# A change to a kernel

A Trainium2 kernel in raw Bass. Each change is traced through the code before it is run; then its result is given, and at the end why.

## The inputs

From the reference program:

~~~python
kernel_name = 'mk_gnn_preln_d1_gnn_r8_00ccca'
_drawn_inputs = setup_inputs
def setup_inputs(seed: int=0):
    np.random.seed(seed)
    _w = jnp.asarray
    def _rec_inputs():
        import jax
        import jax.numpy as jnp
        _gk = jax.random.key(seed)
        x = -0.0003713 + 1 * jax.random.normal(jax.random.fold_in(_gk, 1), (6250, 256), jnp.float32)
        _s = jax.random.randint(jax.random.fold_in(_gk, 2), (50000,), 0, 6250, jnp.int32)
        _d = jax.random.randint(jax.random.fold_in(_gk, 3), (50000,), 0, 6250, jnp.int32)
        _loop = jnp.arange(6250, dtype=jnp.int32)
        src = jnp.concatenate([_s, _d, _loop])
        dst = jnp.concatenate([_d, _s, _loop])
        _o = jnp.argsort(dst, stable=True)
        src = src[_o]
        dst = dst[_o]
        edge_attr_64 = -9.77346e-05 + 0.999888 * jax.random.normal(jax.random.fold_in(_gk, 12), (106250, 64), jnp.float32)
        return (x, src, dst, edge_attr_64)
    x, src, dst, edge_attr_64 = _rec_inputs()
    def _L0_gnn_setup():
        import jax, jax.numpy as jnp
        import numpy as np
        ALPHA = 0.2
        key = jax.random.key(seed)
        ks = jax.random.split(key, 6)
        N, E, F_IN, F_OUT, E_DIM = (6250, 100000, 256, 256, 64)
        h = jax.random.normal(ks[0], (N, F_IN), dtype=jnp.float32)
        e_feat = jax.random.normal(ks[1], (E, E_DIM), dtype=jnp.float32)
        W = jax.random.normal(ks[2], (F_OUT, F_IN), dtype=jnp.float32) * (1.0 / np.sqrt(F_IN))
        A = jax.random.normal(ks[3], (1, 2 * F_OUT + E_DIM), dtype=jnp.float32) * 0.05
        src = jax.random.randint(ks[4], (E,), 0, N, dtype=jnp.int32)
        dst = jax.random.randint(ks[5], (E,), 0, N, dtype=jnp.int32)
        return {'h': h, 'e_feat': e_feat, 'W': W, 'A': A, 'src': src, 'dst': dst}
    _L0_gnn_all = _L0_gnn_setup()
    _L0_gnn_in = {k: v for k, v in _L0_gnn_all.items() if k in ('W', 'A')}
    del _L0_gnn_all
    return {'x': x, 'src': src, 'dst': dst, 'edge_attr_64': edge_attr_64, 'L0_gnn_W': _L0_gnn_in['W'], 'L0_gnn_A': _L0_gnn_in['A']}
def setup_inputs(seed=0):
    import zlib
    import numpy as np
    out = dict(_drawn_inputs(seed))
    spreads = {}
    factors = {}
    for name, (base, spread) in spreads.items():
        noise = np.random.default_rng([zlib.crc32(name.encode()), seed]).standard_normal(out[name].shape)
        drawn = base * np.exp(spread * noise) if base else spread * noise
        out[name] = jnp.asarray(drawn.astype(out[name].dtype))
    for name, factor in factors.items():
        out[name] = (out[name] * factor).astype(out[name].dtype)
    return out
~~~

## The kernel

This version passes the check below. Parts that the changes do not touch are left out, as marked.

~~~python
from contextlib import ExitStack
import concourse.bass as bass
from concourse import mybir
from concourse.alu_op_type import AluOpType as ALU
ACT = mybir.ActivationFunctionType
F32 = mybir.dt.float32
BF16 = mybir.dt.bfloat16
I32 = mybir.dt.int32
I16 = mybir.dt.int16
AX = mybir.AxisListType
SLOPE = 0.2
EPS = 1e-5
BIG = 2.0 ** 100
TINY = 1e-30
UNROLL = 4
HALO = 64
SHARED = 6
PAD_NODE = 10 ** 6
def on_row(table, index_column):
    return dict(in_=table, in_offset=bass.IndirectOffsetOnAxis(ap=index_column, axis=0), out_offset=None)
class Step:
    def __init__(self, c, i=None):
        self.c, self.i = c, i
    def times(self, m, add=0):
        rest = m * self.c + add
        if self.i is None:
            return rest
        assert rest >= 0, "a wait's value stays above zero"
        return UNROLL * m * self.i + rest
    def turns(self, n, d=0):
        rest = (self.c + d) // n
        return rest if self.i is None else UNROLL // n * self.i + rest
    def plus(self, d):
        return Step(self.c + d, self.i)
def wait(engine, semaphore, value):
    if not isinstance(value, int) or value > 0:
        engine.wait_ge(semaphore, value)
def gnn_kernel(nc, x, src, dst, edge_attr, W, A, out):
    N, F = x.shape
    E, FE = edge_attr.shape
    WN = CH = 125
    NW, NC = N // WN, E // CH
    assert N == NW * WN and E == NC * CH and F == 256
    KF = F // 128
    ONE, S, ROW = F, F + 1, F + 2
    NT, GRP = 10, 5
    NS = NW // NT
    NP, ON_PE = 3, 6
    ON_DVE = NT - ON_PE
    NH = 3
    FRONT_P = 112
    assert ON_PE == 2 * NP
    ST = F + 3
    G = NC // NW
    NB = NW + 1
    FRONT = 192
    PADDED = FRONT + CH * (NB * G - 2) + CH + HALO
    BACK = PADDED - FRONT - E
    BACK_ROWS = next(r for r in (16, 15, 14, 13, 12, 11, 10, 9, 8) if BACK % r == 0 and BACK // r + FRONT // 16 <= 256)
    EP = E // CH
# ... lines 61 to 63 left out
    RB = NC // 10
    RB_P = RB // 16 * 16
    dst_pad = nc.dram_tensor("dst_pad", (PADDED,), I32).ap()
    dst16_pad = nc.dram_tensor("dst16_pad", (NB * G * CH,), I16).ap()
    r_pad = nc.dram_tensor("r_pad", (PADDED,), F32).ap()
    table = nc.dram_tensor("node_table", (N, ROW), F32).ap()
    state = nc.dram_tensor("node_state", (N, ST), F32).ap()
    with ExitStack() as top:
        def sb(name, shape, dt, where=top):
            return where.enter_context(nc.sbuf_tensor(name, shape, dt))
        def ps(name, shape, where=top):
            return where.enter_context(nc.psum_tensor(name, shape, F32))
        def sem(name, where=top):
            return where.enter_context(nc.semaphore(name))
        x_all = sb("x_all", [WN, NW, F], F32)
# ... lines 79 to 85 left out
        ae_bc = sb("ae_bc", [WN, FE], F32)
        WT = sb("WT", [128, KF, F], F32)
        ident = sb("ident", [128, 128], F32)
        with ExitStack() as ctx:
# ... lines 90 to 174 left out
            def steps(engine, one):
                for k in range(NS):
                    one(Step(k))
            with nc.Block() as block:
                @block.sync
                def _(sp):
                    def load(k):
                        for j in range(2):
                            t = NT * k + GRP * j
                            done = x_in[k % 2][j]
                            wait(sp, done, 32 * (k // 2))
                            for p, n in ((0, FRONT_P), (FRONT_P, WN - FRONT_P)):
                                sp.dma_start(x_all[p:p + n, t:t + GRP, :], x_tiles[p:p + n, t:t + GRP, :]).then_inc(done, 16)
# ... lines 188 to 239 left out
                    def one(k):
                        h = k.c % NH
                        for j, (t0, t1, ready, value) in enumerate((
                                (0, ON_PE, s_kept, k.times(1, 1)),
                                (ON_PE, NT, dots_made, k.times(2 * ON_DVE, 2 * ON_DVE)))):
                            if k.c == NS - 1 and ready is s_kept:
                                continue
                            wait(pool, ready, value)
                            pool.dma_start(table_tiles[:, bass.ds(k.times(NT, t0), t1 - t0), :],
                                           hs[:, h, t0:t1, :]).then_inc(table_out[h][j], 16)
# ... lines 250 to 283 left out
                    def turn(k, q):
                        wait(pe, h_made, k.times(NT, 2 * q + 2))
                        for t in range(2):
                            for f in range(KF):
                                at = WN * (KF * t + f)
                                mm = nc.tensor.transpose(turn_ps[:, q, at:at + WN],
                                                         hs[:, k.c % NH, 2 * q + t, 128 * f:128 * f + 128],
                                                         ident[0:WN, 0:WN])
                        mm.then_inc(h_turned, 1)
                    def dots(k, q):
                        wait(pe, hT_kept, k.times(NP, q + 1))
                        if q == 0:
                            wait(pe, dots_free, k.times(1, 1))
                        for t in range(2):
                            for f in range(KF):
                                mm = nc.tensor.matmul(dots_ps[:, 2 * q + t, :], hT[:, q, t, f, :], uv_col[:, f, :],
                                                      start=(f == 0), stop=(f == KF - 1))
                        if q == NP - 1:
                            mm.then_inc(dots_done, 1)
                    pe.wait_ge(uv_kept, 1)
                    def turn_rows():
                        pe.wait_ge(wt_kept, 1)
                        pe.wait_ge(uv_bc_kept, 1)
                        for q in range(4):
                            pe.wait_ge(rows_cast[q // 2], 1)
                            for b in range(5):
                                mm = nc.tensor.transpose(turned_rows[q][0:CH, RB * b:RB * b + RB],
                                                         rows_f[:, q // 2, 5 * (q % 2) + b, :], ident[0:RB, 0:RB])
                            mm.then_inc(rows_turned, 1)
                    def one(k):
                        turn(k, 0)
                        turn(k, 1)
                        dots(k, 0)
                        turn(k, 2)
                        dots(k, 1)
                        dots(k, 2)
# ... lines 320 to 326 left out
                def _(act):
# ... lines 328 to 333 left out
                    def root(k):
                        wait(act, var_made, k.times(1, 1))
                        nc.scalar.activation(nt["std"][:], nt["var"][:], ACT.Sqrt).then_inc(std_made, 1)
                    def relu(k, j):
                        h = k.c % 2
                        if j == 0:
                            wait(act, shift_made, k.times(1, 1))
                            for part in range(2):
                                wait(act, table_out[k.c % NH][part], 16 * (k.c // NH))
                        nc.scalar.activation(hs[:, k.c % NH, j, 0:F], x_all[:, bass.ds(k.times(NT, j), 1), :]
                                             .rearrange("p a f -> p (a f)"), ACT.Relu,
                                             bias=shift[:, h, j:j + 1], scale=rstd[:, h, j:j + 1]).then_inc(h_made, 1)
                    def move(k, q):
                        wait(act, h_turned, k.times(NP, q + 1))
                        nc.scalar.copy(hT[:, q].rearrange("p t f n -> p (t f n)"),
                                       turn_ps[:, q, 0:2 * KF * WN]).then_inc(hT_kept, 1)
# ... lines 350 to 373 left out
                    act.wait_ge(wt_turned, 1)
                    nc.scalar.copy(WT[:].rearrange("p a f -> p (a f)"), wt_ps[:]).then_inc(wt_kept, 1)
                    act.sem_inc(dots_free, 1)
                    steps(act, one)
# ... lines 378 to 382 left out
                def _(dve):
                    links = 9
                    def dot(k, j, s):
                        if s == 0:
                            wait(dve, h_made, k.times(NT, ON_PE + j + 1))
                        if 2 * j + s >= 2:
                            wait(dve, dots_made, k.times(2 * ON_DVE, 2 * j + s - 1))
                        kept = dots[:, j:j + 1] if s else hs[:, k.c % NH, ON_PE + j, S:S + 1]
                        nc.vector.tensor_tensor_reduce(junk[:, s, :], hs[:, k.c % NH, ON_PE + j, 0:F], uv_bc[:, s, :],
                                                       1.0, 0.0, ALU.mult, ALU.add, kept).then_inc(dots_made, 1)
                    def edges():
                        dve.wait_ge(rows_kept, 1)
# ... lines 395 to 410 left out
                        for n, (m, a) in enumerate(((-1, -WN), (-1, 0), (1, 1 - WN), (1, 1 - 2 * WN), (-1, 0), (-1, 1))):
                            nc.vector.tensor_scalar(bad[:, n:n + 1], low[:, n:n + 1], float(m), float(a), ALU.mult,
                                                    ALU.add).then_inc(lows, 1)
                        dve.wait_ge(lows, 12)
                        nc.vector.tensor_reduce(bad[:, 6:7], bad[:, 0:6], AX.X, ALU.max).then_inc(bads, 3)
                    def normal(k, dots_of=None):
                        def between(n):
                            if dots_of is not None:
                                dot(dots_of, n // 2, n % 2)
                        h = k.c % 2
                        for j in range(NT):
                            if j % GRP == 0:
                                wait(dve, x_in[h][j // GRP], 32 * k.turns(2, 2))
                            nc.vector.bn_stats(stats[:, j, :], x_all[:, bass.ds(k.times(NT, j), 1), :]
                                               .rearrange("p a f -> p (a f)")).then_inc(stat_done, 1)
                        wait(dve, stat_done, k.times(NT, NT))
                        n = [0]
                        def link(ins):
                            ins().then_inc(chain, 1)
                            n[0] += 1
                            return n[0]
                        def reads(link_number):
                            wait(dve, chain, k.times(links, link_number))
# ... lines 434 to 443 left out
                        nc.vector.tensor_scalar(nt["var"][:], nt["sq_all"][:], 1.0 / F, EPS, ALU.mult,
                                                ALU.add).then_inc(var_made, 1)
                        between(0)
                        between(1)
# ... lines 448 to 462 left out
                        nc.vector.scalar_tensor_tensor(out=shift[:, h], in0=nt["sum"][:], scalar=-0.5,
                                                       in1=rstd[:, h], op0=ALU.mult,
                                                       op1=ALU.mult).then_inc(shift_made, 1)
                        assert n[0] == links
                    nc.vector.memset(line[96:CH, EP:EP + HALO], PAD_NODE).then_inc(line_set, 1)
                    nc.vector.memset(hs[:, :, :, ONE], 1.0).then_inc(hs_set, 1)
                    nc.vector.memset(ones[:], 1.0).then_inc(ones_made, 1)
# ... lines 470 to 477 left out
                    def one(k):
                        wait(dve, dots_moved, k.times(1, 1))
                        if k.c + 1 < NS:
                            normal(k.plus(1), k)
                        for n in range(6 if k.c + 1 < NS else 0, 2 * ON_DVE):
                            dot(k, n // 2, n % 2)
                        wait(dve, dots_made, k.times(2 * ON_DVE, 2 * ON_DVE))
                        nc.vector.tensor_copy(d_all[:, bass.ds(k.times(NT, ON_PE), ON_DVE)],
                                              dots[:]).then_inc(dots_moved, 1)
# ... lines 487 to 495 left out
                    dve.wait_ge(bads, 4)
                    nc.vector.tensor_scalar(flag[:], bad_row[:, 0:1], 0.0, None, ALU.is_gt).then_inc(bads, 1)
                    high, mid, low_part = (d3[:, 1:NW + 1, k] for k in range(3))
                    for n, ins in enumerate((
# ... lines 500 to 509 left out
def sorted_path(nc, g):
    x_all, d3, node_id, iota, ae_bc, WT, ident = (g[k] for k in (
        "x_all", "d3", "node_id", "iota", "ae_bc", "WT", "ident"))
    src_all, rel_all, flag = (g[k] for k in ("src_all", "rel_all", "flag"))
    table, dst_pad, dst16_pad, r_pad = (g[k] for k in ("table", "dst_pad", "dst16_pad", "r_pad"))
    FRONT_P = g["FRONT_P"]
    edge_attr, out = (g[k] for k in ("edge_attr", "out"))
    WN, CH, NW, NC, NB, G, F, FE, KF, ROW, S, FRONT = (g[k] for k in (
        "WN", "CH", "NW", "NC", "NB", "G", "F", "FE", "KF", "ROW", "S", "FRONT"))
    GE = G * CH
    WIDE = CH + 2 * HALO
    LEFT, RIGHT = SHARED + 1, SHARED - 1
    chunk_list = ([(-1, G - RIGHT + b) for b in range(RIGHT)] + [(0, b) for b in range(G)]
                  + [(1, b) for b in range(LEFT)])
    PER_WINDOW = len(chunk_list)
    parts = [range(0, 6), range(6, 12), range(12, 17), range(17, 22), range(22, PER_WINDOW)]
    EARLY = 4
    assert RIGHT + G == 22
    def in_window(w, n):
        kb, b = chunk_list[n]
        if w.i is not None:
            return True
        return 0 <= G * (w.c + kb) - 1 + b < NC
    with ExitStack() as ctx:
        def sb(name, shape, dt):
            return ctx.enter_context(nc.sbuf_tensor(name, shape, dt))
        def ps(name, shape):
            return ctx.enter_context(nc.psum_tensor(name, shape, F32))
        def sem(name):
            return ctx.enter_context(nc.semaphore(name))
        FULL = 128
        rows = sb("gathered_rows", [FULL, UNROLL, G, ROW], F32)
        index = sb("index", [FULL, UNROLL, G], I32)
        ef = sb("ef", [CH, 2, G, FE], F32)
        ef_a = sb("ef_a", [CH, G, FE], F32)
# ... lines 545 to 552 left out
        fall = sb("fall", [G, WIDE - 1], F32)
        cut = sb("cut", [G, 2, WIDE - 1], F32)
        r_wide = sb("r_wide", [G, 2, WIDE], F32)
        fwd = sb("fwd", [G, WIDE], F32)
        bwd = sb("bwd", [G, WIDE], F32)
        top = sb("top", [G, CH], F32)
        both = sb("both", [CH, 2, G], F32)
        leaky = sb("leaky", [CH, 2, G], F32)
        below = sb("below", [CH, G], F32)
        ex = sb("ex", [CH, 2, G], F32)
        rel = sb("rel", [CH, 2, G], F32)
        wts = sb("wts", [CH, PER_WINDOW, WN], F32)
        den = sb("den", [WN, 2], F32)
        agg = sb("agg", [WN, F], F32)
        aggT = sb("aggT", [128, KF, WN], F32)
        o = sb("o", [WN, 2, F], F32)
        acc = ps("acc", [WN, 2, 512])
        z_ps = ps("z_ps", [WN, F])
        aggT_ps = ps("aggT_ps", [128, KF, WN])
        d_ps = ps("d_ps", [CH, 2, 512])
        r_ps = ps("r_ps", [G, CH])
        both_ps = ps("both_ps", [CH, 2, G])
        loaded = [sem(f"loaded{h}") for h in range(2)]
        prepared = sem("prepared")
        index_made = sem("index_made")
        index_cleared = sem("index_cleared")
        gathered = [sem(f"gathered{s}") for s in range(UNROLL)]
        slot_free = sem("slot_free")
        ef_a_made = sem("ef_a_made")
        ee_made = sem("ee_made")
        r_made = sem("r_made")
        r_turned = sem("r_turned")
        r_row_made = sem("r_row_made")
        r_out = [sem(f"r_out{h}") for h in range(2)]
        r_wide_in = [sem(f"r_wide_in{h}") for h in range(2)]
        is_dst_made = sem("is_dst_made")
        d_summed = sem("d_summed")
        d_kept = sem("d_kept")
        fall_made = sem("fall_made")
        scanned = sem("scanned")
        top_made = sem("top_made")
        both_turned = sem("both_turned")
        both_made = sem("both_made")
# ... lines 596 to 604 left out
        aggT_kept = sem("aggT_kept")
        z_made = sem("z_made")
        o_made = sem("o_made")
        stored = [sem(f"stored{h}") for h in range(2)]
        pool_at = sem("pool_at")
        pe_at = sem("pe_at")
        def steps(engine, one):
            turns = (NW - 2) // UNROLL - 1
            for c in range(UNROLL):
                one(Step(c))
            with engine.Fori(0, turns) as i:
                for c in range(UNROLL):
                    one(Step(UNROLL + c, i))
            for c in range(UNROLL + UNROLL * turns, NW + 2):
                one(Step(c))
        def has(k, d, n):
            return k.i is not None or 0 <= k.c + d < n
        def if_sorted(engine, body):
            bad = engine.value_load(flag[0:1, 0:1], min_val=0, max_val=1)
            with engine.If(bad == 0):
                body()
            with engine.Else():
                engine.nop()
        with nc.Block() as block:
            @block.sync
            def _(sp):
                def load(k):
                    h = k.c % 2
                    edges = k.times(GE)
                    wait(sp, prepared, k.times(1, -1))
                    if has(k, 0, NW):
                        for p, n in ((0, FRONT_P), (FRONT_P, CH - FRONT_P)):
                            sp.dma_start(ef[p:p + n, h], edge_attr[bass.ds(edges, GE), :].rearrange(
                                "(g p) c -> p g c", p=CH)[p:p + n]).then_inc(loaded[h], 16)
                    sp.dma_start(dst_bc[:, h], dst16_pad[bass.ds(edges, GE)].partition_broadcast(128)
                                 ).then_inc(loaded[h], 16)
                    sp.dma_start(dst_wide[:, h], wide_rows(dst_pad, k)).then_inc(loaded[h], 16)
                def wide_rows(padded, k):
                    at = padded[bass.ds(k.times(GE, FRONT - CH - HALO), (G - 1) * CH + WIDE)]
                    return bass.AP(tensor=at.tensor, offset=at.offset, ap=[[CH, G], [1, WIDE]])
                def one(k):
# ... lines 646 to 648 left out
                    if has(k, 0, NB):
                        wait(sp, both_turned, k.times(1, -1))
                        wait(sp, r_out[h], 16 * k.turns(2, 2) if has(k, 0, NW) else 0)
                        if not has(k, 0, NW):
                            sp.wait_ge(r_out[1 - h], 16 * k.turns(2, 1))
                        sp.dma_start(r_wide[:, h], wide_rows(r_pad, k)).then_inc(r_wide_in[h], 16)
                    if has(k, -2, NW):
                        w = k.plus(-2)
                        wait(sp, o_made, k.times(1, -1))
                        for p, n in ((0, FRONT_P), (FRONT_P, WN - FRONT_P)):
                            sp.dma_start(out[bass.ds(w.times(WN, p), n), :], o[p:p + n, h]).then_inc(stored[h], 16)
                def body():
                    load(Step(0))
                    load(Step(1))
                    steps(sp, one)
                    sp.wait_ge(stored[0], 32 * ((NW + 1) // 2))
                    sp.wait_ge(stored[1], 32 * (NW // 2))
                if_sorted(sp, body)
            @block.gpsimd
            def _(pool):
                def one(k):
                    s = k.c % UNROLL
                    if not has(k, 0, NW):
                        return
                    wait(pool, slot_free, k.times(1, 1))
                    wait(pool, index_made, k.times(1, 1))
                    pool.sem_inc(pool_at, 1)
                    for j in range(G):
                        pool.indirect_dma_start(out=rows[:, s, j, :],
                                                **on_row(table, index[:, s, j:j + 1])).then_inc(gathered[s], 16)
                def body():
                    nc.gpsimd.memset(index[:], 0).then_inc(index_cleared, 1)
                    pool.sem_inc(slot_free, UNROLL)
                    steps(pool, one)
                if_sorted(pool, body)
            @block.tensor
            def _(pe):
                def targets(k):
# ... lines 687 to 690 left out
                    for b in here:
# ... lines 692 to 697 left out
                        for n, (one_hot, w) in enumerate(hot):
                            mm = nc.tensor.matmul(d_ps[:, h, 3 * b:3 * b + 3], one_hot, d3_now[:, h, w, :],
                                                  start=(n == 0), stop=(n == len(hot) - 1))
                    mm.then_inc(d_summed, 1)
                def sums(w, part):
                    mine = [n for n in parts[part] if in_window(w, n)]
                    if mine:
                        wait(pe, wts_made, w.times(5, part))
                    first = next(n for n in range(PER_WINDOW) if in_window(w, n))
                    last = max(n for n in range(PER_WINDOW) if in_window(w, n))
                    for n in mine:
                        kb, b = chunk_list[n]
                        chunk = G * (w.c + kb) - 1 + b
                        mm = nc.tensor.matmul(acc[:, w.c % 2, 0:F + 1], wts[:, n, :],
                                              rows[0:CH, chunk // G % UNROLL, chunk % G, 0:F + 1],
                                              start=(n == first), stop=(n == last))
                    if mine:
                        mm.then_inc(wts_used, 1)
                    if part == 0 and mine:
                        pe.wait_ge(wts_used, w.times(5, 0))
                        pe.sem_inc(slot_free, 1)
                def one(k):
                    w = k.plus(-1)
                    if has(k, 0, NW):
                        wait(pe, r_made, k.times(1, 1))
                        wait(pe, r_row_made, k.times(1))
                        nc.tensor.transpose(r_ps[:], r[:, k.c % 2, :], ident[0:CH, 0:CH]).then_inc(r_turned, 1)
                    if has(k, -1, NW):
                        wait(pe, agg_made, k.times(1, -2))
                        sums(w, 0)
                    if has(k, -2, NW):
                        wait(pe, agg_made, k.times(1, -1))
                        wait(pe, aggT_kept, k.times(1, -2))
                        for c in range(KF):
                            mm = nc.tensor.transpose(aggT_ps[:, c, :], agg[:, 128 * c:128 * c + 128],
                                                     ident[0:WN, 0:WN])
                        mm.then_inc(agg_turned, 1)
                    if has(k, -1, NW):
                        sums(w, 1)
                    if has(k, -2, NW):
                        wait(pe, aggT_kept, k.times(1, -1))
                        wait(pe, o_made, k.times(1, -2))
                        for c in range(KF):
                            mm = nc.tensor.matmul(z_ps[:], aggT[:, c, :], WT[:, c, :], start=(c == 0),
                                                  stop=(c == KF - 1))
                        mm.then_inc(z_made, 1)
                    if has(k, 1, NB):
                        targets(k.plus(1))
                    late = 2 if k.i is not None or k.c < NB - 2 else 3
                    if has(k, -1, NW) and late == 3:
                        sums(w, 2)
                    if has(k, 0, NB):
                        wait(pe, top_made, k.times(1, 1))
                        wait(pe, both_made, k.times(1))
                        pe.sem_inc(pe_at, 1)
                        nc.tensor.transpose(both_ps[:, 0, :], r_wide[:, k.c % 2, HALO:HALO + CH], ident[0:G, 0:G])
                        nc.tensor.transpose(both_ps[:, 1, :], top[:], ident[0:G, 0:G]).then_inc(both_turned, 1)
                    if has(k, -1, NW):
                        for part in range(late, 5):
                            sums(w, part)
                def body():
                    targets(Step(0))
                    steps(pe, one)
                if_sorted(pe, body)
            @block.scalar
            def _(act):
                def indices(k):
                    nc.scalar.copy(index[0:CH, k.c % UNROLL, :], src_all[:, bass.ds(k.times(G), G)]).then_inc(index_made, 1)
                def one(k):
                    h = k.c % 2
                    if has(k, 2, NW):
                        indices(k.plus(2))
                    if has(k, 0, NW):
                        wait(act, r_turned, k.times(1, 1))
                        wait(act, r_out[h], 16 * k.turns(2))
                        nc.scalar.copy(r_row[:, h, :], r_ps[:]).then_inc(r_row_made, 1)
                        wait(act, r_row_made, k.times(1, 1))
                        act.dma_start(r_pad[bass.ds(k.times(GE, FRONT), GE)].rearrange("(g p) -> g p", p=CH),
                                      r_row[:, h, :]).then_inc(r_out[h], 16)
                    if has(k, -2, NW):
# ... lines 778 to 780 left out
                        wait(act, agg_turned, k.times(1, -1))
                        wait(act, z_made, k.times(1, -2))
                        nc.scalar.copy(aggT[:].rearrange("p k n -> p (k n)"),
                                       aggT_ps[:].rearrange("p k n -> p (k n)")).then_inc(aggT_kept, 1)
# ... lines 785 to 787 left out
                def body():
                    act.wait_ge(index_cleared, 1)
                    indices(Step(0))
                    indices(Step(1))
                    steps(act, one)
                if_sorted(act, body)
            @block.vector
            def _(dve):
                def prepare(k):
                    h = k.c % 2
                    n_loads = 4
                    if has(k, 0, NW):
                        dve.wait_ge(loaded[h], 16 * n_loads * k.turns(2, 2) if k.i is None
                                    else 16 * n_loads * k.turns(2, 2))
                    else:
                        dve.wait_ge(loaded[h], 16 * (n_loads * k.turns(2) + 2))
                    wait(dve, d_summed, k.times(1))
                    for to, of, w in ((slice(0, GE), slice(0, GE), 1),
                                      (slice(GE, GE + LEFT * CH), slice(0, LEFT * CH), 0),
                                      (slice(GE + LEFT * CH, None), slice(GE - RIGHT * CH, GE), 2)):
                        nc.vector.tensor_scalar(is_dst[:, to], dst_bc[0:WN, h, of],
                                                node_id[:, bass.ds(k.times(1, w), 1)], None, ALU.is_equal)
                    nc.vector.tensor_copy(d3_now[:, h], d3[:, bass.ds(k.times(1), 3), :]).then_inc(is_dst_made, 1)
                    wait(dve, fall_made, k.times(2))
                    nc.vector.tensor_tensor(fall[:], dst_wide[:, h, 0:WIDE - 1], dst_wide[:, h, 1:WIDE],
                                            ALU.subtract).then_inc(fall_made, 1)
                    if has(k, 0, NW):
                        nc.vector.tensor_tensor(ef_a[:], ef[:, h], ae_bc[:].unsqueeze(1).broadcast_to([CH, G, FE]),
                                                ALU.mult).then_inc(ef_a_made, 1)
                    dve.wait_ge(fall_made, k.times(2, 1))
                    nc.vector.tensor_scalar(cut[:, h, :], fall[:], BIG, None, ALU.mult).then_inc(fall_made, 1)
                    if has(k, 0, NW):
                        dve.wait_ge(ef_a_made, k.times(1, 1))
                        nc.vector.tensor_reduce(ee[:, h, :], ef_a[:], AX.X, ALU.add).then_inc(ee_made, 1)
                    dve.wait_ge(fall_made, k.times(2, 2))
                    dve.sem_inc(prepared, 1)
                def weights(w, part):
                    mine = [n for n in parts[part] if in_window(w, n)]
                    if not mine:
                        return
                    wait(dve, wts_used, w.times(5, part - 5) if w.i is not None or w.c else 0)
                    for n in mine:
                        kb, b = chunk_list[n]
                        h = (w.c + kb) % 2
                        at = WN * (1 - kb)
                        ins = nc.vector.tensor_scalar(wts[:, n, :], iota[:, at:at + WN], rel[:, h, b:b + 1],
                                                      ex[:, h, b:b + 1], ALU.is_equal, ALU.mult)
                    ins.then_inc(wts_made, 1)
                def one(k):
                    h = k.c % 2
                    if has(k, 0, NW):
                        s = k.c % UNROLL
                        dve.wait_ge(gathered[s], 16 * G * k.turns(UNROLL, UNROLL))
                        dve.wait_ge(ee_made, k.times(1, 1))
                        nc.vector.tensor_tensor(r[:, h, :], rows[0:CH, s, :, S], ee[:, h, :], ALU.add).then_inc(r_made, 1)
                    if has(k, -2, NW):
                        dve.wait_ge(wts_used, k.times(5, -6))
                        nc.vector.tensor_scalar(den[:, 0:1], acc[:, h, F:F + 1], TINY, None, ALU.max).then_inc(den_made, 1)
                        dve.wait_ge(den_made, k.times(2, -3))
                        nc.vector.reciprocal(den[:, 1:2], den[:, 0:1]).then_inc(den_made, 1)
                    if has(k, 1, NB):
                        prepare(k.plus(1))
                    if has(k, 0, NB):
                        dve.wait_ge(d_summed, k.times(1, 1))
                        nc.vector.tensor_reduce(d_dst[:], d_ps[:, h, 0:3 * G].rearrange("p (g c) -> p g c", c=3), AX.X, ALU.add).then_inc(d_kept, 1)
                        wait(dve, wts_made, k.times(5, -2))
                        nc.vector.tensor_copy(rel[:, h, :], rel_all[:, bass.ds(k.times(G), G)]).then_inc(rel_kept, 1)
                    if has(k, -2, NW):
                        dve.wait_ge(z_made, k.times(1, -1))
                        wait(dve, stored[h], 32 * k.turns(2, -2))
                        nc.vector.tensor_tensor(o[:, h, :], z_ps[:], x_all[:, bass.ds(k.times(1, -2), 1), :]
                                                .rearrange("p a f -> p (a f)"), ALU.add).then_inc(o_made, 1)
                    if has(k, 0, NB):
                        dve.wait_ge(r_wide_in[h], 16 * k.turns(2, 2))
                        nc.vector.tensor_tensor_scan(fwd[:, 1:HALO + CH], cut[:, h, 0:HALO + CH - 1],
                                                     r_wide[:, h, 1:HALO + CH], -BIG, ALU.add, ALU.max)
                        nc.vector.tensor_tensor_scan(bwd[:, WIDE - 2:HALO - 1:-1], cut[:, h, WIDE - 2:HALO - 1:-1],
                                                     r_wide[:, h, WIDE - 2:HALO - 1:-1], -BIG, ALU.add,
                                                     ALU.max).then_inc(scanned, 1)
                        dve.wait_ge(scanned, k.times(1, 1))
                        nc.vector.tensor_tensor(top[:], fwd[:, HALO:HALO + CH], bwd[:, HALO:HALO + CH],
                                                ALU.max).then_inc(top_made, 1)
                        dve.wait_ge(both_turned, k.times(1, 1))
                        dve.wait_ge(d_kept, k.times(1, 1))
                        nc.vector.tensor_tensor(both[:], both_ps[:], d_dst[:].unsqueeze(1).broadcast_to([CH, 2, G]),
                                                ALU.add).then_inc(both_made, 1)
                        dve.wait_ge(both_made, k.times(1, 1))
                        nc.vector.scalar_tensor_tensor(out=leaky[:], in0=both[:], scalar=SLOPE, in1=both[:],
                                                       op0=ALU.mult, op1=ALU.max).then_inc(leaky_made, 1)
                        dve.wait_ge(leaky_made, k.times(1, 1))
                        nc.vector.tensor_tensor(below[:], leaky[:, 0], leaky[:, 1], ALU.subtract).then_inc(below_made, 1)
                        dve.wait_ge(ex_made, k.times(1, 1))
                        dve.wait_ge(rel_kept, k.times(1, 1))
                    if has(k, -1, NW):
                        weights(k.plus(-1), EARLY)
                    if has(k, 0, NW):
                        for part in range(EARLY):
                            weights(k, part)
                def body():
                    prepare(Step(0))
                    steps(dve, one)
                if_sorted(dve, body)
def general_path(nc, g):
    x_all, d_all, ae_bc, WT, ident, flag = (g[k] for k in ("x_all", "d_all", "ae_bc", "WT", "ident", "flag"))
    table, state, src, dst, edge_attr, out = (g[k] for k in ("table", "state", "src", "dst", "edge_attr", "out"))
    S, WN, CH, NW, NC, F, FE, KF, ROW, ST, N = (g[k] for k in ("S", "WN", "CH", "NW", "NC", "F", "FE", "KF", "ROW", "ST", "N"))
    DEN, MAX, DCOL = F, F + 1, F + 2
    with ExitStack() as ctx:
        def sb(name, shape, dt):
            return ctx.enter_context(nc.sbuf_tensor(name, shape, dt))
        def ps(name, shape):
            return ctx.enter_context(nc.psum_tensor(name, shape, F32))
        def sem(name):
            return ctx.enter_context(nc.semaphore(name))
# ... lines 902 to 906 left out
        ef = sb("g_ef", [CH, FE], F32)
# ... lines 908 to 927 left out
        aggT = sb("g_aggT", [128, KF, WN], F32)
        ob = sb("g_ob", [WN, F], F32)
        aggT_ps = ps("g_aggT_ps", [128, KF, WN])
        z_ps = ps("g_z_ps", [WN, F])
        made = sem("g_made")
        first_out = sem("g_first_out")
        loaded = sem("g_loaded")
# ... lines 935 to 948 left out
        aggT_kept = sem("g_aggT_kept")
        z_made = sem("g_z_made")
# ... lines 951 to 953 left out
        stored = sem("g_stored")
        chunk_ops = 14
        def if_unsorted(engine, body):
            bad = engine.value_load(flag[0:1, 0:1], min_val=0, max_val=1)
            with engine.If(bad == 1):
                body()
            with engine.Else():
                engine.nop()
        with nc.Block() as block:
            @block.sync
            def _(sp):
                def body():
                    sp.sem_inc(first_out, 16)
                    with sp.Fori(0, 5) as b:
                        sp.wait_ge(first_ready, b + 1)
                        sp.dma_start(state.rearrange("(t p) f -> p t f", p=WN)[:, bass.ds(10 * b, 10), :],
                                     first[:]).then_inc(first_out, 16)
                    sp.wait_ge(first_out, 16 * 6)
                    def load(c):
                        sp.dma_start(si[:], src[bass.ds(CH * c, CH)].rearrange("(p a) -> p a", a=1)).then_inc(loaded, 16)
                        sp.dma_start(di[:], dst[bass.ds(CH * c, CH)].rearrange("(p a) -> p a", a=1)).then_inc(loaded, 16)
                        sp.dma_start(ef[:], edge_attr[bass.ds(CH * c, CH), :]).then_inc(loaded, 16)
                    load(0)
                    with sp.Fori(1, NC) as c:
                        sp.wait_ge(scattered, 16 * c)
                        load(c)
                    sp.sem_inc(stored, 16)
                    sp.sem_inc(ob_made, 1)
                    sp.wait_ge(scattered, 16 * NC)
                    with sp.Fori(0, NW) as w:
                        sp.wait_ge(ob_made, w + 1)
                        sp.dma_start(st[:], state[bass.ds(WN * w, WN), :]).then_inc(state_in, 16)
                        sp.wait_ge(ob_made, w + 2)
                        sp.dma_start(out[bass.ds(WN * w, WN), :], ob[:]).then_inc(stored, 16)
                    sp.wait_ge(stored, 16 * NW + 16)
                if_unsorted(sp, body)
            @block.gpsimd
            def _(pool):
                def body():
                    nc.gpsimd.memset(later[:], 1.0).then_inc(made, 1)
                    pool.wait_ge(made, 1)
                    nc.gpsimd.affine_select(out=later[:], in_=later[:], compare_op=ALU.is_gt, fill=0.0, base=0,
                                            pattern=[[1, CH]], channel_multiplier=-1).then_inc(made, 1)
                    pool.wait_ge(first_out, 16 * 6)
                    with pool.Fori(0, NC) as c:
                        pool.wait_ge(loaded, 48 * c + 48)
                        pool.sem_inc(pool_at, 1)
                        pool.indirect_dma_start(out=hg[:], **on_row(table, si[:])).then_inc(gathered, 16)
                        pool.indirect_dma_start(out=sg[:], **on_row(state, di[:])).then_inc(gathered, 16)
                        pool.wait_ge(new_state, 4 * c + 4)
                        pool.sem_inc(pool_at, 1)
                        pool.indirect_dma_start(out=state, out_offset=bass.IndirectOffsetOnAxis(ap=so[:], axis=0),
                                                in_=sn[:], in_offset=None, bounds_check=N - 1,
                                                oob_is_err=False).then_inc(scattered, 16)
                if_unsorted(pool, body)
            @block.tensor
            def _(pe):
                def body():
                    with pe.Fori(0, NC) as c:
                        pe.wait_ge(rep_made, 2 * c + 2)
                        for s in range(2):
                            mm = nc.tensor.transpose(row_ps[:, s, :], rep[:, s, :], ident[0:CH, 0:CH])
                        mm.then_inc(rows_turned, 1)
                        pe.wait_ge(wt_made, c + 1)
                        nc.tensor.matmul(sum_ps[:], wt[:], hg[:, 0:F + 1], start=True, stop=True).then_inc(summed, 1)
                    with pe.Fori(0, NW) as w:
                        pe.wait_ge(agg_made, w + 1)
                        for k in range(KF):
                            mm = nc.tensor.transpose(aggT_ps[:, k, :], agg[:, 128 * k:128 * k + 128], ident[0:WN, 0:WN])
                        mm.then_inc(agg_turned, 1)
                        pe.wait_ge(aggT_kept, w + 1)
                        for k in range(KF):
                            mm = nc.tensor.matmul(z_ps[:], aggT[:, k, :], WT[:, k, :], start=(k == 0), stop=(k == KF - 1))
                        mm.then_inc(z_made, 1)
                if_unsorted(pe, body)
            @block.scalar
            def _(act):
                def body():
                    with act.Fori(0, NC) as c:
                        act.wait_ge(arg_made, 2 * c + 2)
                        nc.scalar.activation(ex[:], arg[:], ACT.Exp).then_inc(ex_made, 1)
                    with act.Fori(0, NW) as w:
                        act.wait_ge(agg_turned, w + 1)
                        nc.scalar.copy(aggT[:].rearrange("p k n -> p (k n)"),
                                       aggT_ps[:].rearrange("p k n -> p (k n)")).then_inc(aggT_kept, 1)
                if_unsorted(act, body)
            @block.vector
            def _(dve):
                def body():
                    nc.vector.memset(ones[:], 1.0).then_inc(v, 1)
                    nc.vector.memset(first[:], 0.0).then_inc(v, 1)
                    dve.wait_ge(v, 2)
                    nc.vector.memset(first[:, :, MAX], -BIG).then_inc(v, 1)
                    dve.wait_ge(v, 3)
                    dve.wait_ge(made, 2)
                    with dve.Fori(0, 5) as b:
                        dve.wait_ge(first_out, 16 * b + 16)
                        nc.vector.tensor_copy(first[:, :, DCOL], d_all[:, bass.ds(10 * b, 10)]).then_inc(first_ready, 1)
                    with dve.Fori(0, NC) as c:
                        n = [3]
                        def then(ins):
                            n[0] += 1
                            ins.then_inc(v, 1)
                            dve.wait_ge(v, chunk_ops * c + n[0])
                        dstf, ee, r, lg, l, mx, m_new, twice = (col[:, i:i + 1] for i in range(8))
                        dve.wait_ge(loaded, 48 * c + 48)
                        dve.wait_ge(gathered, 32 * c + 32)
                        then(nc.vector.tensor_copy(dstf, di[:]))
# ... lines 1062 to 1064 left out
                        then(nc.vector.scalar_tensor_tensor(out=l, in0=lg, scalar=SLOPE, in1=lg, op0=ALU.mult,
                                                            op1=ALU.max))
                        nc.vector.tensor_scalar(rep[:, 0, :], ones[:], dstf, None, ALU.mult).then_inc(rep_made, 1)
                        nc.vector.tensor_scalar(rep[:, 1, :], ones[:], l, None, ALU.mult).then_inc(rep_made, 1)
                        dve.wait_ge(rows_turned, c + 1)
                        then(nc.vector.tensor_copy(row[:], row_ps[:]))
# ... lines 1071 to 1079 left out
                        nc.vector.scalar_tensor_tensor(out=so[:], in0=twice, scalar=float(2 * N), in1=dstf,
                                                       op0=ALU.mult, op1=ALU.add).then_inc(new_state, 1)
                        nc.vector.tensor_copy(sn[:, MAX:MAX + 1], m_new).then_inc(new_state, 1)
                        nc.vector.tensor_copy(sn[:, DCOL:DCOL + 1], sg[:, DCOL:DCOL + 1]).then_inc(new_state, 1)
# ... lines 1084 to 1103 left out
def kernel(x, src, dst, edge_attr_64, L0_gnn_W, L0_gnn_A):
# ... lines 1105 to 1110 left out
    for name, a in given.items():
        a = np.ascontiguousarray(a)
        arrays[f"in_{name}"] = a
        aps[name] = nc.dram_tensor(f"in_{name}", a.shape, mybir.dt.from_np(a.dtype), kind="ExternalInput").ap()
    aps["out"] = nc.dram_tensor("out", tuple(x.shape), F32, kind="ExternalOutput").ap()
# ... lines 1116 to 1118 left out
~~~

## The check

Each version is built for the chip and then run in the instruction-level simulator with its race detector on. The run must end, and the outputs must be finite and agree with the reference within bounds. A version can fail by a data race, a semaphore race, a deadlock, NaN or inf, wrong values, a read of memory that it has not written, or a refusal by the build. The simulator fills memory that was never written with NaN and refuses most reads of bytes that still belong to an earlier tile.

## Change 1, to the kernel above

~~~diff
--- before.py
+++ after.py
@@ -567,7 +567,8 @@
         aggT = sb("aggT", [128, KF, WN], F32)
         o = sb("o", [WN, 2, F], F32)
         acc = ps("acc", [WN, 2, 512])
-        z_ps = ps("z_ps", [WN, F])
+        z_bank = ps("z_bank", [WN, 512])
+        z_ps, ae_ps = z_bank[:, 0:F], z_bank[:, F:F + FE]
         aggT_ps = ps("aggT_ps", [128, KF, WN])
         d_ps = ps("d_ps", [CH, 2, 512])
         r_ps = ps("r_ps", [G, CH])
@@ -580,6 +581,7 @@
         slot_free = sem("slot_free")
         ef_a_made = sem("ef_a_made")
         ee_made = sem("ee_made")
+        ae_kept = sem("ae_kept")
         r_made = sem("r_made")
         r_turned = sem("r_turned")
         r_row_made = sem("r_row_made")
@@ -738,7 +740,7 @@
                         wait(pe, aggT_kept, k.times(1, -1))
                         wait(pe, o_made, k.times(1, -2))
                         for c in range(KF):
-                            mm = nc.tensor.matmul(z_ps[:], aggT[:, c, :], WT[:, c, :], start=(c == 0),
+                            mm = nc.tensor.matmul(z_ps, aggT[:, c, :], WT[:, c, :], start=(c == 0),
                                                   stop=(c == KF - 1))
                         mm.then_inc(z_made, 1)
                     if has(k, 1, NB):
@@ -812,7 +814,7 @@
                     nc.vector.tensor_tensor(fall[:], dst_wide[:, h, 0:WIDE - 1], dst_wide[:, h, 1:WIDE],
                                             ALU.subtract).then_inc(fall_made, 1)
                     if has(k, 0, NW):
-                        nc.vector.tensor_tensor(ef_a[:], ef[:, h], ae_bc[:].unsqueeze(1).broadcast_to([CH, G, FE]),
+                        nc.vector.tensor_tensor(ef_a[:], ef[:, h], ae_ps.unsqueeze(1).broadcast_to([CH, G, FE]),
                                                 ALU.mult).then_inc(ef_a_made, 1)
                     dve.wait_ge(fall_made, k.times(2, 1))
                     nc.vector.tensor_scalar(cut[:, h, :], fall[:], BIG, None, ALU.mult).then_inc(fall_made, 1)
@@ -855,7 +857,7 @@
                     if has(k, -2, NW):
                         dve.wait_ge(z_made, k.times(1, -1))
                         wait(dve, stored[h], 32 * k.turns(2, -2))
-                        nc.vector.tensor_tensor(o[:, h, :], z_ps[:], x_all[:, bass.ds(k.times(1, -2), 1), :]
+                        nc.vector.tensor_tensor(o[:, h, :], z_ps, x_all[:, bass.ds(k.times(1, -2), 1), :]
                                                 .rearrange("p a f -> p (a f)"), ALU.add).then_inc(o_made, 1)
                     if has(k, 0, NB):
                         dve.wait_ge(r_wide_in[h], 16 * k.turns(2, 2))
@@ -884,6 +886,8 @@
                         for part in range(EARLY):
                             weights(k, part)
                 def body():
+                    nc.vector.tensor_copy(ae_ps, ae_bc[:]).then_inc(ae_kept, 1)
+                    dve.wait_ge(ae_kept, 1)
                     prepare(Step(0))
                     steps(dve, one)
                 if_sorted(dve, body)
~~~

### Trace

1. Hunks in order.
 - PSUM: `z_ps` becomes a view. `z_bank` is [125, 512] fp32 = 2048 bytes; `z_ps` is columns 0:256 and `ae_ps` is columns 256:320 of the same tensor.
 - Semaphore: `ae_kept` is added.
 - PE: the z matmul's output is spelt `z_ps` instead of `z_ps[:]`.
 - DVE `prepare`: the multiply's in1 is `ae_ps` instead of `ae_bc`.
 - DVE `one`: the operand of the `o` add is spelt `z_ps`.
 - DVE `body`: `tensor_copy(ae_ps, ae_bc[:])` increments `ae_kept`, followed by a wait for 1.

2. Space. G = 850/50 = 17. `acc` takes 2 banks, `z_bank` exactly one, `aggT_ps` 1000 bytes, `d_ps` 2 banks, and `r_ps` and `both_ps` are small. With a bank per tensor that is 2+1+1+2+1+1 = 8, so it fits. Old `z_ps` was 1024 bytes and lay within one bank as well.

3. Operand legality. The copy writes fp32 into PSUM from VectorE, a 4-byte dtype. The multiply has `ef[:, h]` in SBUF and `ae_ps` in PSUM, so one PSUM tensor input, which is allowed. The shapes agree: `ae_ps` is [125, 64], broadcast to [125, 17, 64], and CH = WN = 125. The `o` add also has a single PSUM input.

4. Who writes `ae_ps` before the first read? `body` copies it, `dve.wait_ge(ae_kept, 1)` follows, then `prepare(Step(0))` reads it. `ae_kept` has one increment and one wait on the same engine. The body runs once, inside `if_sorted`. This closes by that wait.

5. Do the z matmuls destroy `ae_ps`? `start=(c == 0)` clears written bits over the whole 2 KiB bank in the written quadrants, but not data; columns 256:320 keep their values. No matmul without start targets those columns. The stored values survive on the chip by the Trainium skill's PSUM page.

6. Does the bank now have two engines in it with nothing between them? The PSUM page states that a TensorE write and a VectorE read in one bank and quadrant collide even at disjoint columns, and that guarding must be by bank. Both accesses here span partitions 0 to 124, hence all four quadrants.

7. DVE, step k = 2: it waits `wts_used` for 4, issues den `max`, waits `den_made` for 1, issues `reciprocal`, then calls `prepare(3)`. That waits `loaded`, `prepared`-side inputs and `d_summed` for 3, makes `is_dst`, `d3_now`, `fall`, and then `ef_a`, which reads `ae_ps`. Only later in the step comes `dve.wait_ge(z_made, 1)`.

8. PE, step k = 2: it waits `agg_made`, transposes `agg`, increments `agg_turned`, runs `sums(w, 1)` for w = 1, waits `aggT_kept` for 1, skips `o_made` (value 0), and issues z matmuls into `z_bank`. `sums(1, 1)` waits `wts_made` for 6, which DVE reached in its step 1. The lines making `agg` on ACT are left out; their needed input is den of step 2, which DVE issues before `prepare(3)`. Thus the latest DVE event known to precede the z matmuls is that reciprocal.

9. Is there any edge from `ef_a` of `prepare(3)` to these matmuls? `ef_a_made` and `ee_made` are waited on by DVE only in the printed lines. `is_dst_made` would be for `targets(k+1)`, which PE issues after the z matmuls. `o_made` at k = 2 covers no prior step. No edge found. In the other direction, `prepare(3)` waits `d_summed` 3, from `targets(Step(2))` issued in PE step 1, before these z matmuls. So neither orders the other.

10. Middle trip, k = 20: PE's z waits `o_made` 18, from DVE step 19, and `aggT_kept` 19. DVE reads `ae_ps` in `prepare(21)` before waiting `z_made` 19. The same unordered pair recurs. At k = 48 `prepare(49)` still has the multiply; at k = 49 `prepare(50)` skips it by `has(k, 0, NW)`. Steps 0 and 1 have no z matmul.

11. Could other reads be ordered? `prepare(k)` in step k−1 precedes den of step k in DVE order, and `prepare(k+2)` follows `wait z_made`. Only the pair inside a step is open; formerly `ae_bc` lay in SBUF, so that pair did not exist. The `o` add against the z matmul remains guarded by `z_made` and `o_made`.

12. Weighing: space, operands and initial write close. The fault is the `ef_a` read of `z_bank` against the PE write of `z_bank`, first open at step 2, and both run shortly after den. The forecast is a PSUM bank conflict reported as a race; values alone would likely have stayed right.

Verdict before the run: it fails with a data race (chance of passing: 7 in 100).

### Result

The version failed with a data race.

~~~text
PsumBankConflict: PSUM bank conflict (core 0): PE WRITE(z_bank) and the earlier DVE READ(z_bank) both use PSUM bank 2, partitions 0-31, and nothing orders them: the earlier instruction is DVE instruction #316 and engine PE is only synchronized with DVE instructions through #310.
Prior Instruction I-2995 : DVE TensorTensor out=[dt.float32@ef_a_set:[[1088, 125], [1, 1088]]] in=[dt.float32@ef_set+1088:[[2176, 125], [1, 1088]], dt.float32@z_bank_set+256:[[512, 125], [0, 17], [1, 64]]] op=AluOpType.mult  update:S[ef_a_made]++1
Current Instruction I-1850 :  PE Matmult wait:S[aggT_kept]>=1 out=[dt.float32@z_bank_set:[[512, 125], [1, 256]]] in=[dt.float32@WT_set:[[512, 128], [1, 256]], dt.float32@aggT_set:[[250, 128], [1, 125]]] start_tensor_calc=True stop_tensor_calc=False tile_size=(128, 128) tile_position=(0, 0) 
~~~

## Trying a fix

Steps 7 to 9 found this fault. The Matmult waiting for `aggT_kept` 1 is PE's first z matmul of step 2; DVE #316 is `prepare(3)`'s `ef_a` multiply, past the covered #310. PE needs a wait for that multiply, which `ef_a_made` already signals.

~~~diff
--- before.py
+++ after.py
@@ -740,4 +740,6 @@
                         wait(pe, aggT_kept, k.times(1, -1))
                         wait(pe, o_made, k.times(1, -2))
+                        if has(k, 1, NW):
+                            wait(pe, ef_a_made, k.times(1, 2))
                         for c in range(KF):
                             mm = nc.tensor.matmul(z_ps, aggT[:, c, :], WT[:, c, :], start=(c == 0),
~~~

At step k the wait for k + 2 covers `prepare(k+1)`; the last, at k = 48, asks for all 50 increments. Later reads stay behind `z_made`. The next increment follows that wait too, so the count is safe. `prepare(k+1)` needs `d_summed` k + 1, from PE step k - 1, so no cycle appears there. The remaining risk is a cycle through the left-out SP load lines or another bank pair hidden so far; both look unlikely. Chance of passing: 91 in 100.

The patched version passed the check.

The pass confirms the missing order and that no cycle hides in the left-out SP load lines, which the forecast had to leave open; the patched version was not run on a chip. The wait cures the fault: the z matmuls now follow `prepare(k+1)`'s read of their bank. It gives up the overlap between the two, and the z matmuls and what PE issues after them now also wait for what DVE must finish before that multiply. It keeps the whole change. Waiting for `z_made` before `prepare(k.plus(1))` on DVE is another place, not run.

## Why change 1 failed

The rule comes from the Trainium skill's PSUM page and the message: access is guarded by bank and quadrant, not by address, so disjoint columns do not help. Before the change the multiply read `ae_bc` in SBUF and did not touch z's bank.

A chip would be exposed too: the same page reports `PSUM_COLLISION` and wrong data for colliding reads when the two overlap in time (not run).

The trace in hindsight. The forecast before the first run was right, and by the true cause. Steps 6 to 9 decided it; the patched version passed with one edge added from the multiply to the matmul, which bears them out.

Step 12's "values alone would likely have stayed right" was not tested by these runs and does not carry over to a chip: on a collision the PSUM page says colliding readers mostly get wrong data. Step 7's "`prepared`-side inputs" matches no wait in `prepare`, which waits `loaded`, `d_summed`, `fall_made` and `ef_a_made` and only increments `prepared`; the verdict does not rest on it. The counts hold: G = 17, eight banks, `d_summed` 3, `wts_made` 6, `z_made` 19 at k = 20.

Steps 8, 9 and 11 partly rested on left-out lines (the making of `agg`, the head of `targets`). The failing run settles the missing edge for step 2. It stopped there, so that the middle trips were open too is the code's reading; the patched version's wait stands in those trips as well.

To carry over. When a Vector operand moves from SBUF into spare columns of a PSUM bank that TensorE writes, check that waits, direct or through other engines, order every read and write of it against every matmul that writes the same bank and a quadrant it shares, in both directions.
